# A change to a kernel

A Trainium2 kernel in Tile for eight cores. Each change is traced through the code before it is run; then its result is given, and at the end why.

## The inputs

From the reference program:

~~~python
kernel_name = 'mk_pixart_resid_d1_seqx_r2_bda9a6'
~~~

The reference program's inputs, by name, type and shape, before any split over the cores:

~~~text
x: bfloat16 [4, 1024, 512]
cond_1024: bfloat16 [4, 512]
ctx_1024: bfloat16 [4, 1024, 512]
L0_xcond_q_mu: bfloat16 [1, 1, 512]
L0_xcond_q_logsig: bfloat16 [1, 1, 512]
L0_xcond_lnkv_g: bfloat16 [512]
L0_xcond_lnkv_b: bfloat16 [512]
L0_xcond_lnq_g: bfloat16 [512]
L0_xcond_lnq_b: bfloat16 [512]
L0_xcond_lnm_g: bfloat16 [512]
L0_xcond_lnm_b: bfloat16 [512]
L0_xcond_lnp_g: bfloat16 [512]
L0_xcond_lnp_b: bfloat16 [512]
L0_xcond_wk: bfloat16 [512, 512]
L0_xcond_bk: bfloat16 [512]
L0_xcond_wv: bfloat16 [512, 512]
L0_xcond_bv: bfloat16 [512]
L0_xcond_wq: bfloat16 [512, 512]
L0_xcond_bq: bfloat16 [512]
L0_xcond_wu: bfloat16 [512, 512]
L0_xcond_bu: bfloat16 [512]
L0_xcond_w1: bfloat16 [512, 512]
L0_xcond_b1: bfloat16 [512]
L0_xcond_w2: bfloat16 [512, 512]
L0_xcond_b2: bfloat16 [512]
L0_ffn_w_router: bfloat16 [512]
L0_ffn_W_qkv: bfloat16 [1536, 512]
L0_ffn_W_out: bfloat16 [512, 512]
L0_ffn_g1: bfloat16 [512]
L0_ffn_g2: bfloat16 [512]
L0_ffn_W1: bfloat16 [1365, 512]
L0_ffn_W2: bfloat16 [1365, 512]
L0_ffn_W3: bfloat16 [512, 1365]
~~~

## The kernel

This version passes the check below. Parts that the changes do not touch are left out, as marked.

~~~python
import numpy as np
import ml_dtypes
from concourse import mybir, bass
from concourse.libnrt import TRN2_NUM_CORES_PER_NODE, PhysicalAddress, get_dma_mask_from_physical, logical_to_physical_core_id
from concourse.kernels.custom_comms.operand import DstId, remote_transfer
F32 = mybir.dt.float32
BF = mybir.dt.bfloat16
F16 = mybir.dt.float16
U32 = mybir.dt.uint32
A = mybir.AluOpType
AF = mybir.ActivationFunctionType
AX = mybir.AxisListType.X
NODE = TRN2_NUM_CORES_PER_NODE
LN_EPS = 1e-5
RMS_EPS = 1e-6
SC = float(np.float32(512.0 ** 0.5))
E_LOG = float(14 * np.log(2.0))
VS = float(2.0 ** 14)
EPS_A = 1e-8
NEG = -30000.0
def input_shard_spec():
    ab = ("core_a", "core_b")
    full = ("core_a", "core_b", "hbm")
    return {
        "x": (ab, "hbm", None),
        "cond_1024": (ab, None),
        "ctx_1024": (ab, "hbm", None),
        "L0_ffn_W_qkv": (full, None),
        "L0_ffn_W_out": (full, None),
        "L0_ffn_W3": (full, None),
    }
def _tables():
    p = np.arange(128)
    cols = []
    tie = []
# ... lines 36 to 39 left out
        for kb in range(4):
# ... lines 41 to 50 left out
        for kb in range(4):
# ... lines 52 to 55 left out
    return np.stack(cols), np.stack(tie)
def p2p(tc, cc, plan, after=None):
    for arm in tc.SwitchCoreId([mybir.EngineType.Pool], n=NODE):
        lg = arm.logical
        r = lg % 8
        taken = 0
        tr = []
        for src, dst, tgt, n, sem in plan(r):
            pd = logical_to_physical_core_id(lg - r + tgt, arm.node_id_4, trn_type="TRN2")
            free = get_dma_mask_from_physical(arm.pa.phys, pd) & ~taken
            mine = [e for e in range(16) if free >> e & 1][:n]
            assert len(mine) == n
            m = sum(1 << e for e in mine)
            taken |= m
            pa = PhysicalAddress.from_phys(pd)
            tr.append(remote_transfer(dst_ids=[DstId(rid=pa.rid, pnc=pa.pnc)], dma_engine_mask=m,
                                      remote_sem=sem.sem, src=src, dst=dst))
        cc.remote_dma_fused(tr)
        if after is not None and r == 0:
            after()
def kernel(tc, ins, outs):
    nc = tc.nc
    out = outs[0]
    V, S, G, PE = nc.vector, nc.scalar, nc.gpsimd, nc.tensor
    X = {k.replace("L0_xcond_", "").replace("L0_ffn_", "f_"): v for k, v in ins.items()}
# ... lines 81 to 87 left out
    with tc.sbuf_pool(name="const", bufs=1) as cp, \
# ... lines 89 to 97 left out
        def C(shape, dt, name):
            return cp.tile(shape, dt, name=name)
        def CA(shape, dt, name):
            return ap.tile(shape, dt, name=name)
        def CB(shape, dt, name):
            return bp.tile(shape, dt, name=name)
        def pa(name="pa"):
            return psA.tile([128, 512], F32, name=name, tag="pa")
        def row(n):
            return X[n].rearrange("(o d) -> o d", o=1)
        cur = [C]
        def bc(name, src, pool=None, eng=None):
            t = (pool or cur[0])([128, 512], BF, "bc_" + name)
            (eng or nc.sync).dma_start(out=t[:], in_=src.broadcast_to([128, 512]))
            return t
        cb = CA([128, 4, 512], BF, "cb")
        wkT = ap.tile([128, 4, 512], BF, name="wkT", tag="wkT")
        wqT = CA([128, 4, 512], BF, "wqT")
        wvT = CA([128, 4, 512], BF, "wvT")
        wu = CA([128, 4, 512], BF, "wu")
        xb = C([128, 4, 512], BF, "xb")
        idf = C([128, 128], F32, "idf")
        tcl = C([128, 280], F32, "tcl")
        rows = CA([32, 128], BF, "rows")
        w1 = CB([128, 4, 512], BF, "w1")
        w2 = CB([128, 4, 512], BF, "w2")
        sq_ = CB([128, 4, 192], BF, "sq_")
        so_ = CB([128, 4, 64], BF, "so_")
# ... lines 126 to 128 left out
        tlA = wp.tile([85, 2, 512], BF, name="tlA", tag="s2")
# ... lines 130 to 132 left out
        for q in range(2):
            nc.scalar.dma_start(out=cb[:, 2 * q:2 * q + 2, :], in_=ctxv[:, 2 * q:2 * q + 2, :])
        nc.sync.dma_start(out=idf[:], in_=ident[:, :])
        nc.sync.dma_start_transpose(out=wkT[:], in_=X["wk"][:, :])
        names = ["lnkv_g", "lnkv_b", "bk", "bv", "lnq_g", "lnm_b"]
        for i, n in enumerate(names):
            nc.gpsimd.dma_start(out=rows[4 * i:4 * i + 4, :], in_=X[n].rearrange("(c p) -> c p", p=128))
        q_ls = bc("qls", X["q_logsig"].rearrange("a b d -> (a b) d"), CA, nc.scalar)
        q_mu = bc("qmu", X["q_mu"].rearrange("a b d -> (a b) d"), CA, nc.scalar)
        nc.sync.dma_start_transpose(out=wqT[:], in_=X["wq"][:, :])
        nc.sync.dma_start(out=xb[:], in_=X["x"].rearrange("a (k p) d -> p (a k) d", p=128))
        nc.sync.dma_start_transpose(out=wvT[:], in_=X["wv"][:, :])
        nc.sync.dma_start(out=tcl[:], in_=tab[bass.ds(pid, 1), :, :].rearrange("o p c -> p (o c)"))
        nc.sync.dma_start(out=wu[:], in_=X["wu"].rearrange("(c p) j -> p c j", p=128))
        bu_r = bc("bu", row("bu"), CA)
        nc.sync.dma_start(out=w1[:], in_=X["w1"].rearrange("(c p) j -> p c j", p=128))
        nc.sync.dma_start(out=w2[:], in_=X["w2"].rearrange("(c p) j -> p c j", p=128))
        c2r = C([2, 512], BF, "c2r")
        nc.sync.dma_start(out=c2r[0:1, :], in_=row("b2"))
        nc.sync.dma_start(out=c2r[1:2, :], in_=X["cond_1024"][:, :])
        b1row = CA([2, 512], BF, "b1row")
        nc.sync.dma_start(out=b1row[:], in_=row("b1").broadcast_to([2, 512]))
        gm_r = bc("gm", row("lnm_g"))
        lg_r = bc("lnpg", row("lnp_g"))
        lb_r = bc("lnpb", row("lnp_b"))
        nc.sync.dma_start(out=tlA[:, 0, :], in_=X["f_W1"][1280:1365, :])
        nc.sync.dma_start(out=tlA[:, 1, :], in_=X["f_W2"][1280:1365, :])
        nc.sync.dma_start(out=t3in[:], in_=X["f_W3"][:, 1280:1365])
        nc.sync.dma_start(out=mask[:, 0:128], in_=trin[:, :])
        mhalf = C([128, 8], F32, "mhalf")
        V.memset(mhalf[:], -0.5)
# ... lines 164 to 166 left out
        V.memset(ones2[:], 1.0)
        onesf = C([128, 128], F32, "onesf")
        V.memset(onesf[:], 1.0)
        id16 = C([128, 128], F16, "id16")
        V.tensor_copy(id16[:], idf[:])
        idb = C([128, 128], BF, "idb")
        V.tensor_copy(idb[:], idf[:])
        def pt_tile():
            return psT.tile([128, 2, 4, 128], F16, name="PT", tag="PT")
        def rstd(ve, name):
            rs = sp.tile([128, 1], F32, name="rs" + name, tag="rs")
            G.tensor_tensor(rs[:], ve, mhalf[:, 0:1], op=A.pow)
            return rs
        def after(one, first):
            tc.add_manual_dep(one.ins, first.ins.name, mybir.DependencyInfo(mybir.DependencyClass.NoSync, mybir.DependencyReason.DATA), reason="order")
        def bn_pair(srcs, name):
            mv = C([128, 2, 2], F32, "mv" + name)
            for i, src in enumerate(srcs):
                st = sp.tile([128, 6], F32, name="st" + name, tag="st")
                bi = V.bn_stats(st[:], src)
                if name[0] == "x":
                    after(bi, xz_last)
                V.bn_aggr(mv[:, i, :], st[:])
            ve = C([128, 2], F32, "ve" + name)
# ... lines 191 to 194 left out
        def sq_ln(src, ssum, name):
            ss = sp.tile([128, 1], F32, name="ssq" + name, tag="ssq")
            jk = wp.tile([128, 512], BF, name="jk", tag="jk")
            sq = S.activation(jk[:], src, AF.Square, scale=float(512.0 ** -0.5), accum_out=ss[:])
            nm = sp.tile([128, 2], F32, name="nm" + name, tag="nm")
            V.tensor_scalar(nm[:, 0:1], ssum, -1.0 / 512, None, op0=A.mult)
            cc_ = V.tensor_scalar(nm[:, 1:2], nm[:, 0:1], nm[:, 0:1], LN_EPS, op0=A.mult, op1=A.subtract)
            ve = sp.tile([128, 1], F32, name="ve" + name, tag="ve")
            vi = V.tensor_scalar(ve[:], ss[:], nm[:, 1:2], None, op0=A.subtract)
            return nm[:, 0:1], rstd(ve[:], name), (sq, vi)
        def transpose_to(src16, dst_ap, name, eng):
            PT = pt_tile()
            for c in range(4):
                PE.transpose(PT[:, 0, c, :], src16[:, c * 128:(c + 1) * 128], id16[:])
            if eng == "v":
                return V.tensor_copy(dst_ap, PT[:, 0])
            return S.copy(dst_ap, PT[:, 0])
        zT = [CB([128, 4, 256], F16, "zT%d" % g) for g in range(2)]
        slots = [CB([128, 512], F32, "slots%d" % kb) for kb in range(4)]
        def make_z(kb, ssum, eng):
            nm, rs, (sq, vi) = sq_ln(slots[kb][:], ssum, "z")
            z = wp.tile([128, 512], F16, name="z", tag="z")
            zi = V.tensor_scalar(z[:], slots[kb][:], nm, rs[:], op0=A.add, op1=A.mult)
            g, kl = kb // 2, kb % 2
            zc = transpose_to(z, zT[g][:, :, kl * 128:(kl + 1) * 128], "z", eng)
            return sq, vi, zi, zc
        warm = sp.tile([128, 1], F32, name="warm", tag="warm")
        S.activation(warm[:], mhalf[:, 0:1], AF.Exp)
        pcol = psD.tile([128, 32], BF, name="pcol", tag="dn")
# ... lines 224 to 226 left out
        wps = psT.tile([128, 512], F32, name="warmp", tag="PT")
        for _ in range(9):
# ... lines 229 to 235 left out
        cbf = {n: colb[:, 4 * i:4 * i + 4] for i, n in enumerate(names)}
        M16 = CA([128, 4, 512], F16, "M16")
        N16 = ap.tile([128, 4, 512], F16, name="N16", tag="wkT")
        def fold(dst, lT, r):
            for i in range(4):
                p = pa("fold")
                for c in range(4):
                    PE.matmul(p[:], lhsT=lT[:, c, i * 128:(i + 1) * 128], rhs=r[:, c, :], start=c == 0, stop=c == 3)
                S.copy(dst[:, i, :], p[:])
        xinT = CA([128, 4, 512], F16, "xinT")
        def ctx_ln(pr):
            xp = psA.tile([128, 4, 2, 128], F16, name="xp", tag="pa")
            ln = bn_pair([cb[:, 2 * pr + i, :] for i in range(2)], "c%d" % pr)
            for i in range(2):
                nb = 2 * pr + i
                mu, rs = ln[i]
                xz = wp.tile([128, 512], F16, name="xz", tag="z1")
# ... lines 253 to 265 left out
        pbk = psD.tile([128, 8], F32, name="pbk", tag="dn")
# ... lines 267 to 273 left out
        KT = CB([128, 2, 4, 512], F16, "KT")
        Vp = CB([128, 8, 512], F16, "Vp")
        Kh = CA([128, 4, 512], F16, "Kh")
        Vh = CA([128, 4, 512], F16, "Vh")
        def both(cc, src, dst, k):
            p2p(tc, cc, lambda r: [(src, dst(r % 2), r, 8, cc.sems[k]), (src, dst(r % 2), r ^ 1, 8, cc.sems[k])])
        def kproj(cc):
            for j in range(4):
                p = pa("pj")
                for c in range(4):
                    PE.matmul(p[:], lhsT=M16[:, c, j * 128:(j + 1) * 128], rhs=xinT[:, c, :], start=c == 0, stop=c == 3)
                S.activation(Kh[:, j, :], p[:], AF.Identity, scale=col["lnq_g"][:, j:j + 1], bias=bKg[:, j:j + 1])
                if j % 2:
                    js = slice(j - 1, j + 1)
                    both(cc, Kh[:, js, :], lambda h: KT[:, h, js, :], 2 + j // 2)
        els = CA([128, 512], F32, "els")
        S.activation(els[:], q_ls[:], AF.Exp)
        def slot_init(kb):
            mu, rs = xst[kb]
            t = wp.tile([128, 512], F32, name="t", tag="t")
            V.scalar_tensor_tensor(t[:], xb[:, kb, :], mu, els[:], op0=A.subtract, op1=A.mult)
            ssum = sp.tile([128, 1], F32, name="ssum", tag="ssum")
            V.scalar_tensor_tensor(slots[kb][:], t[:], rs, q_mu[:], op0=A.mult, op1=A.add, accum_out=ssum[:])
            make_z(kb, ssum[:], "s")
        xst = bn_pair([xb[:, kb, :] for kb in range(2)], "x0") + bn_pair([xb[:, kb, :] for kb in range(2, 4)], "x1")
        gate = C([128, 1], F32, "gate")
        G.tensor_tensor(gate[:], xst[2][1], xst[3][1], op=A.add)
        SX = [[C([128, 2, 2, 2, 4], F32, "SX%d%d" % (it, q)) for q in range(2)] for it in range(3)]
        scx = C([128, 2, 4], F32, "scx")
        hrcv = C([128, 4, 256], F16, "hrcv")
        rrcv = C([128, 512], F16, "rrcv")
        drcv = C([128, 512], F16, "drcv")
        dum = C([128, 4], F16, "dum")
        V.memset(dum[:], 0.0)
        E = [CB([128, 8, 256], F16, "E%d" % g) for g in range(2)]
        z1T = [CB([128, 4, 256], F16, "z1T%d" % g) for g in range(2)]
        zlT = [CB([128, 4, 256], F16, "zlT%d" % g) for g in range(2)]
        geT = [CB([128, 4, 256], F16, "geT%d" % g) for g in range(2)]
        glT = [CB([128, 4, 256], F16, "glT%d" % g) for g in range(2)]
        b1r = C([2, 512], F16, "b1r")
        onesb = C([2, 128], BF, "onesb")
        V.memset(onesb[:], 1.0)
        t3s = C([85, 64], BF, "t3s")
        def pair(cc, src, dst, n, k):
            p2p(tc, cc, lambda r: [(src, dst, r ^ 1, n, cc.sems[k])])
            cc.wait_inc(cc.sems[k], n, acquire=[dst])
        def logits(it, g, pr, e0=None):
            L = psA.tile([128, 2, 256], F32, name="L", tag="pa")
            for i in range(2):
                nb = 2 * pr + i
                for c in range(4):
                    PE.matmul(L[:, i, :], lhsT=KT[:, nb // 4, c, nb % 4 * 128:nb % 4 * 128 + 128], rhs=zT[g][:, c, :], start=c == 0, stop=c == 3)
            q, o = pr // 2, 2 * (pr % 2)
            sx = SX[it][q]
            red = V.tensor_reduce(sx[:, 0, g, 0, o:o + 2], L[:], axis=AX, op=A.max)
            order = last[0] if g == 0 and it else None
            if order and pr < 3:
                after(red, order[pr][0])
            nb_ = sp.tile([128, 2], F32, name="nbias", tag="nbias")
            V.tensor_scalar(nb_[:], sx[:, 0, g, 0, o:o + 2], -SC, E_LOG, op0=A.mult, op1=A.add)
            for i in range(2):
                ex = S.activation(E[g][:, 2 * pr + i, :], L[:, i, :], AF.Exp, bias=nb_[:, i:i + 1], scale=SC, accum_out=sx[:, 0, g, 1, o + i:o + i + 1])
                if order and pr < 3 and i == 0:
                    after(ex, order[pr][1])
                if e0 is not None and i == 0:
                    after(ex, e0)
        last = [None, None]
        def scale_e(g, q, we):
            for i in range(4):
                nb = 4 * q + i
                op = V.tensor_scalar(E[g][:, nb, :], E[g][:, nb, :], we[:, g, i:i + 1], EPS_A * VS, op0=A.mult, op1=A.add)
            return op
        def weights(it, q):
            sx = SX[it][q]
            m_all = sx[:, :, :, 0, :].rearrange("p a g n -> p (a g) n")
            s_all = sx[:, :, :, 1, :].rearrange("p a g n -> p (a g) n")
            M = sp.tile([128, 4], F32, name="M", tag="M")
            mi = V.tensor_reduce(M[:], sx[:, :, :, 0, :].rearrange("p a g n -> p n (a g)"), axis=AX, op=A.max)
            d = sp.tile([128, 4, 4], F32, name="d", tag="d")
            V.tensor_tensor(d[:], m_all, M[:].rearrange("p (o n) -> p o n", o=1).broadcast_to([128, 4, 4]), op=A.subtract)
            e = sp.tile([128, 4, 4], F32, name="e", tag="e")
            e_op = S.activation(e[:], d[:], AF.Exp, scale=SC)
            if q:
                pre = sp.tile([128, 1], F32, name="pre", tag="pre")
                S.activation(pre[:], e[:, 0, 0:1], AF.Gelu)
            es = sp.tile([128, 4, 4], F32, name="es", tag="es")
            V.scalar_tensor_tensor(es[:], e[:], 1.0 / VS, s_all, op0=A.mult, op1=A.mult)
            ss = sp.tile([128, 4], F32, name="ss", tag="ss")
            V.tensor_reduce(ss[:], es[:].rearrange("p s n -> p n s"), axis=AX, op=A.add)
            rs = sp.tile([128, 4], F32, name="rS", tag="rS")
            V.reciprocal(rs[:], ss[:])
            we = sp.tile([128, 2, 4], F32, name="we", tag="we")
            V.tensor_tensor(we[:], e[:, 0:2, :], rs[:].rearrange("p (o n) -> p o n", o=1).broadcast_to([128, 2, 4]), op=A.mult)
            return we, e_op, scale_e(0, q, we)
        def upd():
            us = [pa("u") for _ in range(4)]
            dn = psD.tile([128, 4, 2], F32, name="dn", tag="dn")
            def lh(kb, nb):
                return E[kb // 2][:, nb, kb % 2 * 128:kb % 2 * 128 + 128]
            def den(kb, nb):
                q, i = nb // 4, nb % 4
                PE.matmul(dn[:, kb, q:q + 1], lhsT=lh(kb, nb), rhs=ones16[:, 0:1], start=i == 0, stop=i == 3)
            def num(kb, nb):
                PE.matmul(us[kb][:], lhsT=lh(kb, nb), rhs=Vp[:, nb, :], start=nb == 0, stop=nb == 7)
            for kb in range(4):
# ... lines 379 to 387 left out
            dd = sp.tile([128, 4], F32, name="dd", tag="dd")
            V.tensor_reduce(dd[:], dn[:], axis=AX, op=A.add)
            rd = sp.tile([128, 4], F32, name="rd", tag="rd")
            V.reciprocal(rd[:], dd[:])
            return us, rd
        def mlp_in(kb, u, rd, prev):
            s1 = bp.tile([128, 512], F32, name="s1", tag="s1_%d" % kb, bufs=1)
            ssum = sp.tile([128, 1], F32, name="ssum", tag="ssum")
            s1i = V.scalar_tensor_tensor(s1[:], u[:], rd[:, kb:kb + 1], slots[kb][:], op0=A.mult, op1=A.add, accum_out=ssum[:])
            nm, rs, (_, vi) = sq_ln(s1[:], ssum[:], "s1")
            tz = wp.tile([128, 512], F32, name="tz", tag="t")
            V.scalar_tensor_tensor(tz[:], s1[:], nm, gm_r[:], op0=A.add, op1=A.mult)
            z1 = wp.tile([128, 512], F16, name="z1", tag="z1")
            V.tensor_scalar(z1[:], tz[:], rs[:], None, op0=A.mult)
            zl = bp.tile([128, 512], F16, name="zl", tag="zl", bufs=2)
            zli = V.scalar_tensor_tensor(zl[:], tz[:], rs[:], z1[:], op0=A.mult, op1=A.subtract)
            if prev is not None:
                after(s1i, prev[0 if kb == 1 else 1])
                if kb == 1:
                    after(vi, prev[1])
            PT = pt_tile()
            for h_, zz in enumerate((z1, zl)):
                for c in range(4):
                    PE.transpose(PT[:, h_, c, :], zz[:, c * 128:(c + 1) * 128], id16[:])
            ks = slice(kb % 2 * 128, kb % 2 * 128 + 128)
            S.copy(z1T[kb // 2][:, :, ks], PT[:, 0])
            S.copy(zlT[kb // 2][:, :, ks], PT[:, 1])
            return s1, (vi, zli)
        def mlp_h(g):
            for fh in range(2):
                hp = psA.tile([128, 2, 256], F32, name="hp", tag="pa")
                for fi in range(2):
                    sl = slice((2 * fh + fi) * 128, (2 * fh + fi + 1) * 128)
                    PE.matmul(hp[:, fi, :], lhsT=b1r[:, sl], rhs=ones2[:], start=True, stop=False)
                    for c in range(4):
                        PE.matmul(hp[:, fi, :], lhsT=w1[:, c, sl], rhs=z1T[g][:, c, :], start=False, stop=False)
                        PE.matmul(hp[:, fi, :], lhsT=w1[:, c, sl], rhs=zlT[g][:, c, :], start=False, stop=c == 3)
                fs = slice(2 * fh, 2 * fh + 2)
                S.activation(geT[g][:, fs, :], hp[:], AF.Gelu)
                gf = bp.tile([128, 2, 256], F32, name="gf", tag="gf", bufs=2)
                S.activation(gf[:], hp[:], AF.Gelu)
                G.tensor_tensor(glT[g][:, fs, :], gf[:], geT[g][:, fs, :], op=A.subtract)
            if g:
                pre = sp.tile([128, 1], F32, name="pre", tag="pre")
                S.activation(pre[:], gf[:, 0, 0:1], AF.Exp)
        def mlp_o(it, kb, s1):
            wo = pa("wo")
            g, ks = kb // 2, slice(kb % 2 * 128, kb % 2 * 128 + 128)
            PE.matmul(wo[:], lhsT=onesb[:], rhs=c2r[:], start=True, stop=False)
            for f in range(4):
                PE.matmul(wo[:], lhsT=geT[g][:, f, ks], rhs=w2[:, f, :], start=False, stop=False)
            for f in range(4):
                PE.matmul(wo[:], lhsT=glT[g][:, f, ks], rhs=w2[:, f, :], start=False, stop=f == 3)
            s2 = wp.tile([128, 512], F32, name="s2", tag="s2")
            ssum = sp.tile([128, 1], F32, name="ssum", tag="ssum")
            V.scalar_tensor_tensor(s2[:], wo[:], 1.0, s1[:], op0=A.mult, op1=A.add, accum_out=ssum[:])
            nm, rs, (sq, vi) = sq_ln(s2[:], ssum[:], "s2")
            return s2, nm, rs, sq, vi
        def mlp_s(kb, st, x2=None):
            s2, nm, rs, sq, vi = st
            t = wp.tile([128, 512], F32, name="t", tag="t")
            ti = V.scalar_tensor_tensor(t[:], s2[:], nm, lg_r[:], op0=A.add, op1=A.mult)
            ssum2 = sp.tile([128, 1], F32, name="ssum2", tag="ssum2")
            if x2 is None:
                sl = V.scalar_tensor_tensor(slots[kb][:], t[:], rs[:], lb_r[:], op0=A.mult, op1=A.add, accum_out=ssum2[:])
            else:
                sl = V.scalar_tensor_tensor(x2[:], t[:], rs[:], x2[:], op0=A.mult, op1=A.add, accum_out=ssum2[:])
            return ssum2, ti, sl
        def keep_warm(n):
            w = psT.tile([128, 512], F32, name="warmp", tag="PT")
            for k in range(n):
                PE.matmul(w[:], lhsT=id16[:], rhs=KT[:, 0, 0, :], start=True, stop=True)
        def soft(it, cc, base, fill=None):
            for pr in range(4):
                logits(it, 0, pr)
            if fill:
                fill()
            logits(it, 1, 0)
            logits(it, 1, 1)
            pair(cc, SX[it][0][:, 0], SX[it][0][:, 1], 4, base)
            logits(it, 1, 2)
            w0, e0, op = weights(it, 0)
            logits(it, 1, 3, e0)
            pair(cc, SX[it][1][:, 0], SX[it][1][:, 1], 4, base + 1)
            keep_warm(10)
            scale_e(1, 0, w0)
            w1_, _, op = weights(it, 1)
            return scale_e(1, 1, w1_)
        def update(it):
            us, rd = upd()
            s1, pv = [None] * 4, None
            for kb in range(4):
                s1[kb], pv = mlp_in(kb, us[kb], rd, pv)
                if kb == 0:
                    keep_warm(6)
            for g in range(2):
                mlp_h(g)
                k0, k1 = 2 * g, 2 * g + 1
                a0 = mlp_o(it, k0, s1[k0])
                if it < 2:
                    b0, _, _ = mlp_s(k0, a0)
                    a1 = mlp_o(it, k1, s1[k1])
                    sq0, vz0, z0, _ = make_z(k0, b0[:], "s")
                    after(sq0, a1[3])
                    after(z0, a1[4])
                    b1, ti, sl = mlp_s(k1, a1)
                    after(ti, a1[4])
                    sqz, vz, zi, zc = make_z(k1, b1[:], "s")
                    last[0] = [(sl, sqz), (vz, sqz), (zi, zc)]
                else:
                    b0, _, _ = mlp_s(k0, a0, x2s[k0])
                    a1 = mlp_o(it, k1, s1[k1])
                    di = score(k0, b0)
                    after(di, a1[4])
                    b1, ti, _ = mlp_s(k1, a1, x2s[k1])
                    after(ti, a1[4])
                    score(k1, b1)
        def score(kb, ssum):
            x2 = x2s[kb]
            ss = sp.tile([128, 1], F32, name="ssqx", tag="ssq")
            jk = wp.tile([128, 512], BF, name="jk", tag="jk")
            S.activation(jk[:], x2[:], AF.Square, scale=float(512.0 ** -0.5), accum_out=ss[:])
            nm = C([128, 2], F32, "nmx%d" % kb)
            V.tensor_scalar(nm[:, 0:1], ssum[:], -1.0 / 512, None, op0=A.mult)
            V.tensor_scalar(nm[:, 1:2], nm[:, 0:1], nm[:, 0:1], LN_EPS, op0=A.mult, op1=A.subtract)
            junk = wp.tile([128, 512], F32, name="junk", tag="t")
            dot = sp.tile([128, 1], F32, name="dot", tag="dot")
            di = V.scalar_tensor_tensor(junk[:], x2[:], 1.0, wr_r[:], op0=A.mult, op1=A.mult, accum_out=dot[:])
            dt = sp.tile([128, 1], F32, name="dt", tag="dt")
            V.scalar_tensor_tensor(dt[:], nm[:, 0:1], swr[:], dot[:], op0=A.mult, op1=A.add)
            ve = sp.tile([128, 1], F32, name="vex", tag="ve")
            V.tensor_scalar(ve[:], ss[:], nm[:, 1:2], None, op0=A.subtract)
            G.tensor_tensor(rsx[:, kb:kb + 1], ve[:], mhalf[:, 0:1], op=A.pow)
            scis.append(V.tensor_tensor(scx[:, 0, kb:kb + 1], dt[:], rsx[:, kb:kb + 1], op=A.mult))
            nmx.append(nm)
            return di
        rsx = C([128, 4], F32, "rsx")
        swr = C([128, 1], F32, "swr")
        scis, nmx, x2s = [], [], []
        bV_ = []
        def vproj(cc):
            for nb in range(4):
                p = pa("pv")
                for c in range(4):
                    PE.matmul(p[:], lhsT=xinT[:, c, nb * 128:(nb + 1) * 128], rhs=N16[:, c, :], start=c == 0, stop=c == 3)
                V.tensor_tensor(Vh[:, nb, :], p[:], bV_[0][:], op=A.add)
                if nb % 2:
                    ns = slice(nb - 1, nb + 1)
                    both(cc, Vh[:, ns, :], lambda h: Vp[:, 4 * h + nb - 1:4 * h + nb + 1, :], 4 + nb // 2)
        with tc.collective(replica_groups=groups, shared_outs=[t[:] for t in SX[0]] + [KT[:], Vp[:], gate[:]], sems=6, alternate_barrier_sems=True) as cc:
            slot_init(0)
            slot_init(1)
            kproj(cc)
            slot_init(2)
            slot_init(3)
            fold(N16, wvT, wu)
            bvw = CA([128, 4, 128], BF, "bvw")
            V.tensor_copy(bvw[:], cbf["bv"].rearrange("p (c o) -> p c o", o=1).broadcast_to([128, 4, 128]))
            pbv = pa("pbv")
            for c in range(4):
                PE.matmul(pbv[:], lhsT=bvw[:, c, :], rhs=wu[:, c, :], start=c == 0, stop=c == 3)
            bV = CA([128, 512], F32, "bV")
            V.tensor_tensor(bV[:], pbv[:], bu_r[:], op=A.add)
            bV_.append(bV)
            for k in range(2):
                cc.wait_inc(cc.sems[2 + k], 16, acquire=[KT[:, h, 2 * k:2 * k + 2, :] for h in range(2)])
            soft0 = soft(0, cc, 0, lambda: vproj(cc))
            for k in range(2):
                cc.wait_inc(cc.sems[4 + k], 16, acquire=[Vp[:, 4 * h + 2 * k:4 * h + 2 * k + 2, :] for h in range(2)])
        nc.sync.dma_start_transpose(out=sq_[:], in_=X["f_W_qkv"][:, :])
        nc.sync.dma_start_transpose(out=so_[:], in_=X["f_W_out"][:, :])
        nc.sync.dma_start_transpose(out=s3_[:], in_=X["f_W3"][:, 0:1280])
        nc.sync.dma_start_transpose(out=s1_[:], in_=X["f_W1"][bass.ds(pid * 160, 160), :])
        nc.sync.dma_start_transpose(out=s2_[:], in_=X["f_W2"][bass.ds(pid * 160, 160), :])
        def hilo(dst, src, name):
            h = wp.tile([2, 512], F16, name=name + "_h", tag="z")
            V.tensor_copy(h[:], src)
            l = wp.tile([2, 512], F32, name=name + "_l", tag="s2")
            V.tensor_tensor(l[:], src, h[:], op=A.subtract)
            V.tensor_scalar(l[:], l[:], tcl[0:2, 10:11], None, op0=A.mult)
            V.scalar_tensor_tensor(dst, h[:], tcl[0:2, 9:10], l[:], op0=A.mult, op1=A.add)
        lb2 = CA([128, 4, 2], BF, "lb2")
        V.tensor_copy(lb2[:], cbf["lnm_b"].rearrange("p (c o) -> p c o", o=1).broadcast_to([128, 4, 2]))
        pb = pa("pb")
        for c in range(4):
            PE.matmul(pb[0:2, :], lhsT=lb2[:, c, :], rhs=w1[:, c, :], start=c == 0, stop=c == 3)
        b1s = wp.tile([2, 512], F32, name="b1s", tag="t")
        after(V.tensor_tensor(b1s[:], pb[0:2, :], b1row[:], op=A.add), soft0)
        hilo(b1r[:], b1s[:], "b1v")
        pam.__exit__(None, None, None)
        pgm = tc.sbuf_pool(name="gatp", bufs=1)
        gp = pgm.__enter__()
        qkvT = gp.tile([128, 4, 1536], BF, name="qkvT")
        woT = gp.tile([128, 4, 512], BF, name="woT")
        w1T = gp.tile([128, 4, 1376], BF, name="w1T")
        w2T = gp.tile([128, 4, 1376], BF, name="w2T")
        w3T = gp.tile([128, 11, 512], BF, name="w3T")
        gat = gp.tile([128, 7, 4, 512], BF, name="gat")
        cur[0] = lambda s_, d_, n_: gp.tile(s_, d_, name=n_)
        wr_r = bc("wr", row("f_w_router"))
        g1_r = bc("g1", row("f_g1"))
        g2_r = bc("g2", row("f_g2"))
        V.tensor_reduce(swr[:], wr_r[:], axis=AX, op=A.add)
        mi = V.tensor_scalar(mask[:, 128:256], onesf[:], tcl[:, 0:1], None, op0=A.mult)
        after(mi, soft0)
        p12 = psD.tile([128, 8, 88], BF, name="p12", tag="dn")
        for w_ in range(2):
            for c in range(4):
                PE.transpose(p12[:, 4 * w_ + c, 0:85], tlA[:, w_, c * 128:(c + 1) * 128], idb[0:85, 0:85])
        after(V.tensor_copy(w1T[:, :, 1280:1365], p12[:, 0:4, 0:85]), soft0)
        after(V.tensor_copy(w2T[:, :, 1280:1365], p12[:, 4:8, 0:85]), soft0)
        p3 = psD.tile([128, 64], BF, name="p3", tag="dn")
        PE.transpose(p3[0:85, :], t3in[:], idb[0:64, 0:64])
        V.tensor_copy(t3s[:], p3[0:85, :])
        ffw = [(qkvT[:], sq_[:]), (woT[:], so_[:]), (w3T[:, 0:10, :], s3_[:]), (w1T[:, :, 0:1280], s1_[:]), (w2T[:, :, 0:1280], s2_[:]),
               (w3T[0:85, 10:11, :], t3s[:].rearrange("p (c i) -> p c i", c=1))]
        shared = [t[:] for a in SX[1:] for t in a] + [t[:] for t in (scx, hrcv, rrcv, drcv, gat, dum, qkvT, woT, w1T, w2T, w3T)]
        with tc.collective(replica_groups=groups, shared_outs=shared, sems=14, alternate_barrier_sems=True) as cc:
            fsum, fsum2 = 0, 0
            for k in (0, 1, 2, 5):
                fsum += cc.remote_dma_broadcast_einops(ffw[k][0], ffw[k][1], remote_sem=cc.sems[9], repeat="R p c i -> S p c (R i)")
            for kb in range(4):
                x2 = gp.tile([128, 512], F32, name="x2_%d" % kb)
                G.tensor_tensor(x2[:], lb_r[:], xb[:, kb, :], op=A.add)
                x2s.append(x2)
            update(0)
            for it in range(1, 3):
# ... lines 615 to 619 left out
            pbm.__exit__(None, None, None)
            pcm = tc.sbuf_pool(name="ffnp", bufs=1, side="right")
            fp = pcm.__enter__()
            def F(shape, dt, name):
                return fp.tile(shape, dt, name=name)
            iota16 = F([128, 256], F16, "iota16")
            G.tensor_copy(iota16[:], tcl[:, 16:272])
            tie = F([128, 5, 512], BF, "tie")
            nc.sync.dma_start(out=tie[:], in_=tabt[bass.ds(pid, 1), :, :, :].rearrange("o p k c -> p (o k) c"))
            ob = F([128, 4, 512], BF, "ob")
            h16 = F([128, 4, 512], F16, "h16")
            rw16 = F([128, 4, 512], F16, "rw16")
            pair(cc, scx[:, 0], scx[:, 1], 4, 4)
            rkh = F([128, 2, 4], F32, "rkh")
            P = F([128, 4, 256], F16, "P")
            def ranks(hh):
                pr_ = pa("prow")
                for kb in range(4):
                    dg = fp.tile([128, 128], F32, name="dg", tag="dg", bufs=8)
                    V.tensor_scalar(dg[:], idf[:], scx[:, hh, kb:kb + 1], None, op0=A.mult)
                    PE.matmul(pr_[:, kb * 128:(kb + 1) * 128], lhsT=onesf[:], rhs=dg[:], start=True, stop=True)
                for kb in range(4):
                    junk = wp.tile([128, 512], BF, name="junk2", tag="jk")
                    V.scalar_tensor_tensor(junk[:], pr_[:], scx[:, 0, kb:kb + 1], tie[:, 4 if hh else kb, :], op0=A.subtract, op1=A.is_gt, accum_out=rkh[:, hh, kb:kb + 1])
                    if hh == 1 and kb == 0:
                        w = psT.tile([128, 512], F32, name="warmp", tag="PT")
                        for _ in range(7):
                            PE.matmul(w[:], lhsT=idb[:], rhs=junk[:], start=True, stop=True)
            r2 = sp.tile([128, 4], F32, name="r2", tag="r2")
            r2i = V.tensor_tensor(r2[:], rsx[:], rsx[:], op=A.mult)
            ve1 = sp.tile([128, 4], F32, name="ve1", tag="ve1")
            V.tensor_scalar(ve1[:], r2[:], -LN_EPS, 1.0 + RMS_EPS, op0=A.mult, op1=A.add)
            r1 = F([128, 4], F32, "r1")
            G.tensor_tensor(r1[:], ve1[:], mhalf[:, 0:4], op=A.pow)
            xls = []
            for kb in range(4):
                nr_ = sp.tile([128, 1], F32, name="nr_", tag="nr_")
                V.tensor_tensor(nr_[:], nmx[kb][:, 0:1], rsx[:, kb:kb + 1], op=A.mult)
                xl = F([128, 512], F32, "xl%d" % kb)
                xi = S.activation(xl[:], x2s[kb][:], AF.Identity, scale=rsx[:, kb:kb + 1], bias=nr_[:])
                xg = F([128, 512], F32, "xg%d" % kb)
                after(xi, scis[3])
                after(G.tensor_tensor(xg[:], xl[:], g1_r[:], op=A.mult), scis[3])
                S.activation(h16[:, kb, :], xg[:], AF.Copy, scale=r1[:, kb:kb + 1])
                xls.append(xl)
            for kb in range(4):
                S.copy(rw16[:, kb, :], xls[kb][:])
            ranks(0)
            ranks(1)
            rk = F([128, 4], F32, "rk")
            V.tensor_tensor(rk[:], rkh[:, 0, :], rkh[:, 1, :], op=A.add)
            for kb in range(4):
                V.tensor_scalar(P[:, kb, :], iota16[:], rk[:, kb:kb + 1], None, op0=A.is_equal)
            hsnd = F([128, 4, 256], F16, "hsnd")
            hown = F([128, 4, 256], F16, "hown")
            for c2_ in range(2):
                ph = pa("ph")
                for ci in range(2):
                    c = 2 * c2_ + ci
# ... lines 679 to 688 left out
            for oth in (1, 0):
                pw = pa("pw")
                for kb in range(4):
                    PE.matmul(pw[:], lhsT=P[:, kb, oth * 128:(oth + 1) * 128], rhs=rw16[:, kb, :], start=kb == 0, stop=kb == 3)
                if oth:
                    S.copy(rsnd[:], pw[:])
                else:
                    S.copy(xown[:], pw[:])
            pair(cc, rsnd[:], rrcv[:], 16, 6)
            cc.wait_inc(cc.sems[9], fsum, acquire=[t[:] for t in (qkvT, woT, w3T)])
            cc.wait_inc(cc.sems[13], fsum2, acquire=[w1T[:], w2T[:]])
            hT = F([128, 4, 256], F16, "hT")
            V.tensor_tensor(hT[:], hown[:], hrcv[:], op=A.add)
            QT = F([128, 4, 128], F16, "QT")
            KT2 = F([128, 4, 256], F16, "KT2")
            V2 = F([128, 2, 512], F16, "V2")
            pq = pa("pq")
            for j in range(4):
                for c in range(4):
# ... lines 708 to 719 left out
            def att_scores(h0):
                pe_ = fp.tile([128, 2, 256], F16, name="pexp", tag="pexp", bufs=3)
                msk = fp.tile([128, 2, 256], F32, name="msk", tag="msk", bufs=3)
                for i in range(2):
                    h = h0 + i
                    j, hh = h // 4, h % 4
                    psc = pa("psc")
                    PE.matmul(psc[:, 0:256], lhsT=QT[32 * hh:32 * hh + 32, j, :], rhs=KT2[32 * hh:32 * hh + 32, j, :], start=True, stop=True)
                    ti = V.tensor_tensor_reduce(out=msk[:, i, :], in0=psc[:, 0:256], in1=mask[:], scale=-aT, scalar=3.0e38, op0=A.add, op1=A.min, accum_out=mx[:, h:h + 1])
                    S.activation(pe_[:, i, :], msk[:, i, :], AF.Exp, bias=mx[:, h:h + 1], scale=-1.0, accum_out=sm[:, h:h + 1])
                return pe_, ti
            def att_out(h0, pe_, ti):
                PT = pt_tile()
# ... lines 733 to 735 left out
                pT = fp.tile([128, 4, 128], F16, name="pT", tag="pT", bufs=2)
                ci = V.tensor_copy(pT[:], PT[:, 0])
                if ti is not None:
                    after(ci, ti)
                for i in range(2):
                    h = h0 + i
# ... lines 742 to 745 left out
            for t_ in range(2):
                pv = pa("pv2")
                for c in range(4):
                    PE.matmul(pv[:], lhsT=hT[:, c, t_ * 128:(t_ + 1) * 128], rhs=qkvT[:, c, 1024:1536], start=c == 0, stop=c == 3)
                S.copy(V2[:, t_, :], pv[:])
            po = pa("po")
            for h0 in range(0, 16, 2):
                att_out(h0, cur_[0], nxt[1] if nxt else None)
                cur_ = nxt
                nxt = att_scores(h0 + 4) if h0 + 4 < 16 else None
            xs = xown
            xsi = G.tensor_tensor(xs[:], xown[:], rrcv[:], op=A.add)
            for kb in range(4):
                after(G.tensor_tensor(x2s[kb][:], x2s[kb][:], xls[kb][:], op=A.add), xsi)
            rsm = F([128, 16], F32, "rsm")
            V.reciprocal(rsm[:], sm[:])
            o16 = fp.tile([128, 512], F16, name="o16", tag="o16")
            V.tensor_tensor(o16[:].rearrange("p (h e) -> p h e", h=16), po[:].rearrange("p (h e) -> p h e", h=16),
                            rsm[:].rearrange("p (h o) -> p h o", o=1).broadcast_to([128, 16, 32]), op=A.mult)
            oT = F([128, 4, 128], F16, "oT")
            transpose_to(o16, oT[:], "o", "v")
            px = pa("px")
            for c in range(4):
                PE.matmul(px[:], lhsT=oT[:, c, :], rhs=woT[:, c, :], start=c == 0, stop=c == 3)
            w = psT.tile([128, 512], F32, name="warmp", tag="PT")
            for _ in range(10):
                PE.matmul(w[:], lhsT=idb[:], rhs=woT[:, 0, :], start=True, stop=True)
            y = F([128, 512], F32, "y")
            V.tensor_tensor(y[:], px[:], xs[:], op=A.add)
            ssq = F([128, 1], F32, "ssq")
            jk = wp.tile([128, 512], BF, name="jk", tag="jk")
            S.activation(jk[:], y[:], AF.Square, accum_out=ssq[:])
            xa = F([128, 512], F32, "xa")
            S.copy(xa[:], px[:])
            ve = sp.tile([128, 1], F32, name="ve2", tag="ve")
            V.tensor_scalar(ve[:], ssq[:], 1.0 / 512, RMS_EPS, op0=A.mult, op1=A.add)
            r2 = rstd(ve[:], "rms2")
            h2 = fp.tile([128, 512], F16, name="h2", tag="o16")
# ... lines 784 to 787 left out
            for fb in range(3):
                fs = list(range(4 * fb, min(4 * fb + 4, 11)))
                pu, pv = pa("pu"), pa("pvv")
                for w_, p_ in ((w1T, pu), (w2T, pv)):
                    for k_, f in enumerate(fs):
                        n = min(128, 1365 - f * 128)
                        for c in range(4):
                            PE.matmul(p_[0:n, k_ * 128:(k_ + 1) * 128], lhsT=w_[:, c, f * 128:f * 128 + n], rhs=h2T[:, c, :], start=c == 0, stop=c == 3)
                segs = [(0, len(fs), 128)] if fb < 2 else [(0, 2, 128), (2, 3, 85)]
                for a_, b_, n in segs:
                    sl = slice(a_ * 128, b_ * 128)
                    th = wp.tile([128, 512], F32, name="th", tag="t")
                    S.activation(th[0:n, sl], pu[0:n, sl], AF.Tanh, scale=0.5)
                    t2 = wp.tile([128, 512], F32, name="t2", tag="s2")
                    V.scalar_tensor_tensor(t2[0:n, sl], th[0:n, sl], 1.0, pu[0:n, sl], op0=A.add, op1=A.mult)
                    V.tensor_tensor(gT[0:n, 4 * fb + a_:4 * fb + b_, :].rearrange("p f k -> p (f k)"), t2[0:n, sl], pv[0:n, sl], op=A.mult)
            PTs = F([128, 2, 4, 128], F16, "PTs")
            PT = pt_tile()
            for blk in range(2):
                for kb in range(4):
                    PE.transpose(PT[:, blk, kb, :], P[:, kb, blk * 128:(blk + 1) * 128], id16[:])
                S.copy(PTs[:, blk], PT[:, blk])
            p3o = pa("p3o")
            for f in range(11):
                n = min(128, 1365 - f * 128)
# ... lines 813 to 816 left out
            for kb in range(4):
# ... lines 818 to 822 left out
                p2p(tc, cc, lambda r: [(ob[:, kb], gat[:, r - 1, kb], 0, 8, sem)] if r else [(ones16[:, 0:1], dum[:, kb:kb + 1], 0, 8, sem)],
                    after=lambda: cc.wait_inc(sem, 64, acquire=[gat[:, :, kb], dum[:, kb:kb + 1]]))
        ov = out.rearrange("b (h k p) d -> p (b h) k d", h=2, k=4, p=128)
        with tc.If(pid == 0):
# ... lines 827 to 832 left out
~~~

## The check

Each version is built for the chip and then run in the instruction-level simulator with its race detector on. The run must end, and the outputs must be finite and agree with the reference within bounds. A version can fail by a data race, a semaphore race, a deadlock, NaN or inf, wrong values, a read of memory that it has not written, or a refusal by the build. The simulator fills memory that was never written with NaN and refuses most reads of bytes that still belong to an earlier tile. Tile gives a tile its slot at its first write; tiles of one tag take their slots in the order in which the code first writes them, while other ready work may be reordered; a deadlock over slots is found when the kernel is built. The race detector takes semaphore waits and drains, with what follows from them, as order. Queue order serves between TensorE's matmuls and transposes, except in the row-tile case below; on another engine it does not order a compute instruction's write after an earlier compute instruction's read, whatever the distance. It also counts as data races, when nothing orders them, two engines on one PSUM bank and 32-partition quadrant, reads included; two matmuls from different row tiles of one tiling mode into one bank and quadrant; and two Pool instructions in which different Q7 cores both read or both write the same 16 partitions, the cores being counted from each operand's start partition. A wait on an engine's compute instruction covers its earlier compute instructions. Most reads of SBUF or PSUM bytes last written under another tensor's name are refused, padding included.

## Change 1, to the kernel above

~~~diff
--- before.py
+++ after.py
@@ -147,9 +147,8 @@
         bu_r = bc("bu", row("bu"), CA)
         nc.sync.dma_start(out=w1[:], in_=X["w1"].rearrange("(c p) j -> p c j", p=128))
         nc.sync.dma_start(out=w2[:], in_=X["w2"].rearrange("(c p) j -> p c j", p=128))
-        c2r = C([2, 512], BF, "c2r")
-        nc.sync.dma_start(out=c2r[0:1, :], in_=row("b2"))
-        nc.sync.dma_start(out=c2r[1:2, :], in_=X["cond_1024"][:, :])
+        b2_r = bc("b2", row("b2"), CA)
+        cd_r = bc("cond", X["cond_1024"], CA)
         b1row = CA([2, 512], BF, "b1row")
         nc.sync.dma_start(out=b1row[:], in_=row("b1").broadcast_to([2, 512]))
         gm_r = bc("gm", row("lnm_g"))
@@ -311,8 +310,8 @@
         geT = [CB([128, 4, 256], F16, "geT%d" % g) for g in range(2)]
         glT = [CB([128, 4, 256], F16, "glT%d" % g) for g in range(2)]
         b1r = C([2, 512], F16, "b1r")
-        onesb = C([2, 128], BF, "onesb")
-        V.memset(onesb[:], 1.0)
+        c2b = C([128, 512], F32, "c2b")
+        G.tensor_tensor(c2b[:], b2_r[:], cd_r[:], op=A.add)
         t3s = C([85, 64], BF, "t3s")
         def pair(cc, src, dst, n, k):
             p2p(tc, cc, lambda r: [(src, dst, r ^ 1, n, cc.sems[k])])
@@ -433,9 +432,8 @@
         def mlp_o(it, kb, s1):
             wo = pa("wo")
             g, ks = kb // 2, slice(kb % 2 * 128, kb % 2 * 128 + 128)
-            PE.matmul(wo[:], lhsT=onesb[:], rhs=c2r[:], start=True, stop=False)
             for f in range(4):
-                PE.matmul(wo[:], lhsT=geT[g][:, f, ks], rhs=w2[:, f, :], start=False, stop=False)
+                PE.matmul(wo[:], lhsT=geT[g][:, f, ks], rhs=w2[:, f, :], start=f == 0, stop=False)
             for f in range(4):
                 PE.matmul(wo[:], lhsT=glT[g][:, f, ks], rhs=w2[:, f, :], start=False, stop=f == 3)
             s2 = wp.tile([128, 512], F32, name="s2", tag="s2")
@@ -480,6 +478,9 @@
                 s1[kb], pv = mlp_in(kb, us[kb], rd, pv)
                 if kb == 0:
                     keep_warm(6)
+                if kb % 2:
+                    for k in (kb - 1, kb):
+                        after(G.tensor_tensor(s1[k][:], s1[k][:], c2b[:], op=A.add), pv[1])
             for g in range(2):
                 mlp_h(g)
                 k0, k1 = 2 * g, 2 * g + 1
@@ -498,9 +499,9 @@
                     b0, _, _ = mlp_s(k0, a0, x2s[k0])
                     a1 = mlp_o(it, k1, s1[k1])
                     di = score(k0, b0)
-                    after(di, a1[4])
                     b1, ti, _ = mlp_s(k1, a1, x2s[k1])
                     after(ti, a1[4])
+                    after(di, ti)
                     score(k1, b1)
         def score(kb, ssum):
             x2 = x2s[kb]
@@ -524,13 +525,19 @@
         rsx = C([128, 4], F32, "rsx")
         swr = C([128, 1], F32, "swr")
         scis, nmx, x2s = [], [], []
-        bV_ = []
         def vproj(cc):
+            bvw = CA([128, 4, 128], BF, "bvw")
+            V.tensor_copy(bvw[:], cbf["bv"].rearrange("p (c o) -> p c o", o=1).broadcast_to([128, 4, 128]))
+            pbv = pa("pbv")
+            for c in range(4):
+                PE.matmul(pbv[:], lhsT=bvw[:, c, :], rhs=wu[:, c, :], start=c == 0, stop=c == 3)
+            bV = CA([128, 512], F32, "bV")
+            V.tensor_tensor(bV[:], pbv[:], bu_r[:], op=A.add)
             for nb in range(4):
                 p = pa("pv")
                 for c in range(4):
                     PE.matmul(p[:], lhsT=xinT[:, c, nb * 128:(nb + 1) * 128], rhs=N16[:, c, :], start=c == 0, stop=c == 3)
-                V.tensor_tensor(Vh[:, nb, :], p[:], bV_[0][:], op=A.add)
+                V.tensor_tensor(Vh[:, nb, :], p[:], bV[:], op=A.add)
                 if nb % 2:
                     ns = slice(nb - 1, nb + 1)
                     both(cc, Vh[:, ns, :], lambda h: Vp[:, 4 * h + nb - 1:4 * h + nb + 1, :], 4 + nb // 2)
@@ -541,14 +548,6 @@
             slot_init(2)
             slot_init(3)
             fold(N16, wvT, wu)
-            bvw = CA([128, 4, 128], BF, "bvw")
-            V.tensor_copy(bvw[:], cbf["bv"].rearrange("p (c o) -> p c o", o=1).broadcast_to([128, 4, 128]))
-            pbv = pa("pbv")
-            for c in range(4):
-                PE.matmul(pbv[:], lhsT=bvw[:, c, :], rhs=wu[:, c, :], start=c == 0, stop=c == 3)
-            bV = CA([128, 512], F32, "bV")
-            V.tensor_tensor(bV[:], pbv[:], bu_r[:], op=A.add)
-            bV_.append(bV)
             for k in range(2):
                 cc.wait_inc(cc.sems[2 + k], 16, acquire=[KT[:, h, 2 * k:2 * k + 2, :] for h in range(2)])
             soft0 = soft(0, cc, 0, lambda: vproj(cc))
@@ -632,15 +631,22 @@
             pair(cc, scx[:, 0], scx[:, 1], 4, 4)
             rkh = F([128, 2, 4], F32, "rkh")
             P = F([128, 4, 256], F16, "P")
-            def ranks(hh):
+            def diag(hh):
+                dgs = []
+                for kb in range(4):
+                    dg = fp.tile([128, 128], F32, name="dg", tag="dg", bufs=8)
+                    di = V.tensor_scalar(dg[:], idf[:], scx[:, hh, kb:kb + 1], None, op0=A.mult)
+                    dgs.append(dg)
+                return dgs, di
+            def ranks(hh, dgs, first=None):
                 pr_ = pa("prow")
                 for kb in range(4):
-                    dg = fp.tile([128, 128], F32, name="dg", tag="dg", bufs=8)
-                    V.tensor_scalar(dg[:], idf[:], scx[:, hh, kb:kb + 1], None, op0=A.mult)
-                    PE.matmul(pr_[:, kb * 128:(kb + 1) * 128], lhsT=onesf[:], rhs=dg[:], start=True, stop=True)
+                    PE.matmul(pr_[:, kb * 128:(kb + 1) * 128], lhsT=onesf[:], rhs=dgs[kb][:], start=True, stop=True)
                 for kb in range(4):
                     junk = wp.tile([128, 512], BF, name="junk2", tag="jk")
-                    V.scalar_tensor_tensor(junk[:], pr_[:], scx[:, 0, kb:kb + 1], tie[:, 4 if hh else kb, :], op0=A.subtract, op1=A.is_gt, accum_out=rkh[:, hh, kb:kb + 1])
+                    ji = V.scalar_tensor_tensor(junk[:], pr_[:], scx[:, 0, kb:kb + 1], tie[:, 4 if hh else kb, :], op0=A.subtract, op1=A.is_gt, accum_out=rkh[:, hh, kb:kb + 1])
+                    if first is not None and kb == 1:
+                        after(ji, first)
                     if hh == 1 and kb == 0:
                         w = psT.tile([128, 512], F32, name="warmp", tag="PT")
                         for _ in range(7):
@@ -664,8 +670,10 @@
                 xls.append(xl)
             for kb in range(4):
                 S.copy(rw16[:, kb, :], xls[kb][:])
-            ranks(0)
-            ranks(1)
+            dg0, _ = diag(0)
+            dg1, di1 = diag(1)
+            ranks(0, dg0, di1)
+            ranks(1, dg1)
             rk = F([128, 4], F32, "rk")
             V.tensor_tensor(rk[:], rkh[:, 0, :], rkh[:, 1, :], op=A.add)
             for kb in range(4):
@@ -769,7 +777,7 @@
                 PE.matmul(px[:], lhsT=oT[:, c, :], rhs=woT[:, c, :], start=c == 0, stop=c == 3)
             w = psT.tile([128, 512], F32, name="warmp", tag="PT")
             for _ in range(10):
-                PE.matmul(w[:], lhsT=idb[:], rhs=woT[:, 0, :], start=True, stop=True)
+                PE.matmul(w[:], lhsT=oT[:, 0, :], rhs=woT[:, 0, :], start=True, stop=True)
             y = F([128, 512], F32, "y")
             V.tensor_tensor(y[:], px[:], xs[:], op=A.add)
             ssq = F([128, 1], F32, "ssq")
~~~

### Trace

1. The hunks, in order.
 - Loads: `c2r` ([2,512] BF, const) gives way to `b2_r` and `cd_r` ([128,512] BF, pool `CA`).
 - `onesb` gives way to `c2b` ([128,512] F32, const), written by a Pool add.
 - `mlp_o`: the `onesb` x `c2r` matmul goes; `start=f == 0` moves to the first `geT` matmul.
 - `update`: Pool adds `c2b` into `s1[k]` in place, two tiles after each odd `kb`.
 - `update`, last iteration: `after(di, a1[4])` becomes `after(di, ti)`, where `ti` comes from the later `mlp_s(k1, ...)`.
 - `vproj`: `bvw`, `pbv` and `bV` move inside it.
 - `ranks` is split into `diag` (tag `dg`, 8 slots) and `ranks`, with one new order edge.
 - The keep-warm matmul takes `oT` in place of `idb`.

2. Loads. `bc` calls `CA([128, 512], BF, "bc_" + name)` and broadcasts a one-row source. `X["cond_1024"][:, :]` filled `c2r[1:2, :]`, so it is one row of 512, and `broadcast_to([128, 512])` suits it. The names `bc_b2` and `bc_cond` match no other printed name. `CA` grows by 2 x 1024 = 2048 bytes per partition. Const grows by 2048 - 1024 - 256 = 768 bytes. The pool totals cannot be formed from the printed lines.

3. `c2b`. Is it written before its first read, by a legal engine? Pool adds two SBUF BF tiles into an SBUF F32 tile, and no PSUM is involved. Its readers are the adds in `update`, traced later, in the second collective. `CA` is closed by `pam.__exit__` before that, but `c2b` is in const and stays. Its inputs are read before the close. This holds.

4. `mlp_o` accumulation. The group for `wo` is now `geT` f = 0 with start, f = 1..3, `glT` f = 0..2, then f = 3 with stop. That is eight matmuls over [128,512] F32, one bank, with the flag on the first. All use the whole array, so there are no row tiles. Removing the constant matmul removes its reads of `onesb` and `c2r` and no explicit wait.

5. Value of the constant. Earlier, s2 was `wo` + s1 with b2 + cond inside `wo`. Now s1 holds s1 + `c2b`. Does the layer norm of s1 see the constant? `sq_ln(s1[:], ...)` and the `tz` instruction read s1 in `mlp_in`, traced before the Pool add, so Tile makes the Pool write wait for the ScalarE and VectorE reads. The `V.scalar_tensor_tensor(s2[:], wo[:], 1.0, s1[:], ...)` comes later in the trace and waits for Pool. The value is the same up to rounding.

6. The new edges of those adds. After kb = 1, `pv[1]` is `zli` of kb = 1, so the adds for k = 0 and 1 follow it; after kb = 3 the adds for k = 2 and 3 follow `zli` of kb = 3. Each target was traced earlier. `s1_%d` has one slot per kb, and no later tile of that tag is needed before the add. No cycle arises here.

7. `vproj`. `bV` is written before the first `V.tensor_tensor(Vh[:, nb, :], p[:], bV[:], op=A.add)` in the same function. `pbv` takes a `pa` slot after the four logits tiles of g = 0 and before the `pv` tiles, and its only reader is the next VectorE add. `wu` and `cbf` are live. The slot is freed without any later work.

8. `ranks`. `diag(0)` then `diag(1)` write eight `dg` tiles, exactly the eight slots, so none waits on a matmul. `after(ji, first)` at kb = 1 of `ranks(0)` points at `di1`, traced earlier, which needs `scx[:, 1]`, already awaited by `pair`. The `jk` tile of kb = 1 has not been overtaken by anything that `di1` needs. The edge points backward and closes no cycle.

9. The keep-warm matmul. `oT` F16 [128,128] against `woT` BF is the pairing that `px` uses four lines above. It writes a scratch PSUM tile.

10. The last iteration, it = 2. Which way does `after(di, ti)` point? For g = 0 the trace order is: `mlp_s(k0, a0, x2s[k0])`, `mlp_o(it, k1, ...)`, `score(k0, b0)`, `mlp_s(k1, a1, x2s[k1])`. `di` is `V.scalar_tensor_tensor(junk[:], x2[:], 1.0, wr_r[:], ...)`, and `ti` is `V.scalar_tensor_tensor(t[:], s2[:], nm, lg_r[:], ...)` of k1. The edge makes `di`, traced first, wait for `ti`, traced after it. Every other printed `after` names an instruction traced earlier.

11. Do the two share a tag? In `score`: `junk = wp.tile([128, 512], F32, name="junk", tag="t")`. In `mlp_s`: `t = wp.tile([128, 512], F32, name="t", tag="t")`. Same pool `wp`, same tag. `di` is the only and first write of `junk`; `ti` is the first write of `t` for k1. First writes within tag `t` run t(k0), junk(k0), t(k1), since tiles of one tag are first written in code order. So `ti` cannot come before `di` has taken its slot, while the edge holds `di` until `ti` has been placed.

12. Can spare slots help? The slot count of `wp` is in a line left out, but the order of first writes binds whatever the count: t(k1) is not served before junk(k0). Before the change, `di` waited on `a1[4]`, the `vi` of `mlp_o(k1)`, which writes the `ve` tag and needs no later `t` tile; that edge had no such cycle. In iterations 0 and 1 the other branch runs, with only backward edges, so the knot appears first in `update(2)`, g = 0, and again for g = 1.

13. Weighing. Steps 2 to 9 leave no fault. Steps 10 to 12 give a two-instruction cycle: `di` after `ti` by the manual edge, `ti` after `di` by the order of first writes in tag `t`. It does not depend on timing or on data, and a deadlock over slots is found when the kernel is built, before any value could matter. The forecast is a deadlock reported at build time.

Verdict before the run: it deadlocks (chance of passing: 5 in 100).

### Result

The version deadlocked.

~~~text
concourse.bass_interp.DeadlockException: Deadlock detected!
Tile s2_3789 (needed by I-3791, InstTensorScalarPtr from kernel.py::441) is waiting for a slot of tag 's2' (without tag= or offset=, a tile's tag is its name) of pool 'work' (bufs=2); all of that tag's slots are held by s2_3659, s2_3763.
If the tiles on a line above must be live at the same time, raise bufs= for their tag or give some of them another tag.
Core 0, ins I-3680, InstTensorScalarPtr from kernel.py::516 deadlocked waiting for instruction I-3688, InstTensorScalarPtr from kernel.py::447 to start in instruction I-3680
Core 0, ins I-3682, InstTensorScalarPtr from kernel.py::518 deadlocked waiting for instruction I-3680, InstTensorScalarPtr from kernel.py::516 to complete in instruction I-3682
Core 0, ins I-3686, InstTensorTensor from kernel.py::522 deadlocked waiting for instruction I-3682, InstTensorScalarPtr from kernel.py::518 to complete in instruction I-3686
Core 0, ins I-3688, InstTensorScalarPtr from kernel.py::447 deadlocked waiting for instruction I-3680, InstTensorScalarPtr from kernel.py::516 to start in instruction I-3688
Core 0, ins I-3690, InstTensorScalarPtr from kernel.py::452 deadlocked waiting for instruction I-3688, InstTensorScalarPtr from kernel.py::447 to complete in instruction I-3690
Core 0, ins I-3693, InstActivation from kernel.py::510 deadlocked waiting for instruction I-3690, InstTensorScalarPtr from kernel.py::452 to complete in instruction I-3693
Core 0, ins I-3695, InstTensorScalarPtr from kernel.py::512 deadlocked waiting for instruction I-3690, InstTensorScalarPtr from kernel.py::452 to complete in instruction I-3695
Core 0, ins I-3696, InstTensorScalarPtr from kernel.py::513 deadlocked waiting for instruction I-3695, InstTensorScalarPtr from kernel.py::512 to complete in instruction I-3696
Core 0, ins I-3699, InstTensorScalarPtr from kernel.py::516 deadlocked waiting for instruction I-3690, InstTensorScalarPtr from kernel.py::452 to complete in instruction I-3699
[cut]
~~~

## Trying a fix

Steps 10 to 12 found it: I-3680 (line 516) is `di`, I-3688 (line 447) is `ti`, and each waits for the other to start. The stuck `s2` slots, like the later `score` lines, follow from that. The list is cut. Only `after(di, ti)` needs another target.

~~~diff
--- before.py
+++ after.py
@@ -502,5 +502,5 @@
                     b1, ti, _ = mlp_s(k1, a1, x2s[k1])
                     after(ti, a1[4])
-                    after(di, ti)
+                    after(di, a1[4])
                     score(k1, b1)
         def score(kb, ssum):
~~~

`a1[4]` writes a `ve` tile, is traced before `di` and needs no later `t` tile, so `junk` can take its slot and then `t` of k1. The edge matches the passing version and adds no memory. What remains is a fault that the deadlock hid: the in-place Pool adds, or the `dg` and `jk` order in `ranks`. The trace found none there, which weighs towards a pass. Chance of passing: 90 in 100.

The patched version passed the check.

The pass confirms that the edge to `ti` closed the cycle and that no other fault blocks the check; the patched version was not run on a chip. The patch cures the fault with the passing kernel's edge, adding no order beyond it. It gives up placing `di` after `ti`. A separate tag for `junk` in `score` should also open the cycle, at a cost in space. The trace's open point on pool totals rested on left-out lines.

## Why change 1 failed

The deciding rule is the slot order stated with the check: tiles of one tag are first written in the order in which the code writes them, and a manual edge cannot reverse that. Before the change the edge here was `after(di, a1[4])`. Its target belongs to the earlier-traced `mlp_o` and writes a `ve` tile, so the shared tag `t` was harmless.

On a chip. The build stops while the instructions are being ordered, so no program exists and nothing reaches a chip.

The trace in hindsight. Steps 10 to 12 decided it: edge direction, shared tag and order of first writes. The message agrees with step 12: I-3688 waits for I-3680 to start, and no line shown names a lack of slots for tag `t`; the slot line is about `s2`.

Step 9 is off in a count: "that `px` uses four lines above"; the `px` matmul stands three lines above. Step 10's "Every other printed `after` names an instruction traced earlier" rests partly on left-out lines, because the assignment of `xz_last` is not printed. Step 2's pool totals stayed open for want of the left-out lines; the patched version keeps the change's allocations, so its pass settles that they fit. The trace named no second fault, and none showed.

To carry over. When a manual order edge points to a later-traced instruction, check whether that target, or anything it needs, is the first write of a tile in the same pool tag as a tile first written by the waiting instruction or by one that depends on it. If the held tile comes first in the code, the edge and the tag order form a cycle.
